# A change to a kernel

A Trainium2 kernel in raw Bass for eight cores. Each change is traced through the code before it is run; then its result is given, and at the end why.

## The inputs

From the reference program:

~~~python
kernel_name = 'mk_prb_d1_jaxref_1024_345941'
def setup_inputs(seed: int = 0):
    np.random.seed(seed)
    _w = jnp.asarray
    def _L0_attn_setup():
        import jax, jax.numpy as jnp
        import numpy as np
        from jax import lax
        D_MODEL = 1024
        N_HEADS = 8
        D_HEAD = 64
        D_INNER = N_HEADS * D_HEAD
        B, T = (4, 4096)
        LN_EPS = 1e-05
        NORM_EPS = 1e-12
        key = jax.random.key(seed)
        ks = jax.random.split(key, 6)
        s_proj = (2.0 / (D_MODEL + D_INNER)) ** 0.5
        x = jax.random.normal(ks[0], (B, T, D_MODEL), jnp.float32)
        Wq = jax.random.normal(ks[1], (D_MODEL, D_INNER), jnp.float32) * s_proj
        Wk = jax.random.normal(ks[2], (D_MODEL, D_INNER), jnp.float32) * s_proj
        Wv = jax.random.normal(ks[3], (D_MODEL, D_INNER), jnp.float32) * s_proj
        Wa = jax.random.normal(ks[4], (D_MODEL, D_INNER), jnp.float32) * s_proj
        ba = jnp.full((D_INNER,), 3.0, jnp.float32)
        Wo = jax.random.normal(ks[5], (D_INNER, D_MODEL), jnp.float32) * s_proj
        gamma = jnp.ones((D_MODEL,), jnp.float32)
        beta = jnp.zeros((D_MODEL,), jnp.float32)
        return {'x': x, 'Wq': Wq, 'Wk': Wk, 'Wv': Wv, 'Wa': Wa, 'ba': ba, 'Wo': Wo, 'gamma': gamma, 'beta': beta}
    _L0_attn_in = _L0_attn_setup()
    def _L0_ffn_setup():
        import jax, jax.numpy as jnp
        import numpy as np
        D_IN, D_HID = (1024, 4096)
        def _ternary(key, shape):
            return jax.random.randint(key, shape, -1, 2).astype(jnp.float32)
        def _tlin(x, w, s):
            return jnp.einsum('bsi,oi->bso', x, w) * s
        key = jax.random.key(seed)
        ks = jax.random.split(key, 12)
        inv = lambda fan: 1.0 / np.sqrt(fan).astype(np.float32)
        return {'x': jax.random.normal(ks[0], (4, 2048, D_IN), dtype=jnp.float32), 'w1_w': _ternary(ks[1], (D_HID, D_IN)), 'w1_s': jax.random.uniform(ks[2], (D_HID,), dtype=jnp.float32) * inv(D_IN), 'w2_w': _ternary(ks[3], (D_HID, D_IN)), 'w2_s': jax.random.uniform(ks[4], (D_HID,), dtype=jnp.float32) * inv(D_IN), 'h1_w': _ternary(ks[5], (D_HID, D_HID)), 'h1_s': jax.random.uniform(ks[6], (D_HID,), dtype=jnp.float32) * inv(D_HID), 'h2_w': _ternary(ks[7], (D_HID, D_HID)), 'h2_s': jax.random.uniform(ks[8], (D_HID,), dtype=jnp.float32) * inv(D_HID), 'w3_w': _ternary(ks[9], (D_IN, D_HID)), 'w3_s': jax.random.uniform(ks[10], (D_IN,), dtype=jnp.float32) * inv(D_HID)}
    _L0_ffn_in = _L0_ffn_setup()
    _d = {
        "L0_attn_x": _L0_attn_in["x"],
        "L0_attn_Wq": _L0_attn_in["Wq"],
        "L0_attn_Wk": _L0_attn_in["Wk"],
        "L0_attn_Wv": _L0_attn_in["Wv"],
        "L0_attn_Wa": _L0_attn_in["Wa"],
        "L0_attn_ba": _L0_attn_in["ba"],
        "L0_attn_Wo": _L0_attn_in["Wo"],
        "L0_attn_gamma": _L0_attn_in["gamma"],
        "L0_attn_beta": _L0_attn_in["beta"],
        "L0_ffn_w1_w": _L0_ffn_in["w1_w"],
        "L0_ffn_w1_s": _L0_ffn_in["w1_s"],
        "L0_ffn_w2_w": _L0_ffn_in["w2_w"],
        "L0_ffn_w2_s": _L0_ffn_in["w2_s"],
        "L0_ffn_h1_w": _L0_ffn_in["h1_w"],
        "L0_ffn_h1_s": _L0_ffn_in["h1_s"],
        "L0_ffn_h2_w": _L0_ffn_in["h2_w"],
        "L0_ffn_h2_s": _L0_ffn_in["h2_s"],
        "L0_ffn_w3_w": _L0_ffn_in["w3_w"],
        "L0_ffn_w3_s": _L0_ffn_in["w3_s"],
    }
    _x0 = _d["L0_attn_x"]
    _d["L0_attn_x"] = jax.random.normal(jax.random.fold_in(jax.random.key(seed), 1), (8, 2048, 1024), dtype=_x0.dtype)
    del _x0
    return _d
~~~

## The kernel

This version passes the check below. Parts that the changes do not touch are left out, as marked.

~~~python
import numpy as np
from contextlib import ExitStack
import concourse.bass as bass
import concourse.mybir as mybir
from concourse.bass_utils import run_bass_kernel_spmd
F32 = mybir.dt.float32
BF16 = mybir.dt.bfloat16
AF = mybir.ActivationFunctionType
ALU = mybir.AluOpType
NCORES = 8
D = 1024
DI = 512
DH = 4096
T = 2048
TH = T // 2
NT128 = TH // 128
NTT = TH // 512
NDC = D // 128
NIC = DI // 128
NHC = DH // 128
# ... lines 21 to 24 left out
N_U = NHC * NTT
N_W = NDC * NTT
NKC = NHC // 2
LAYER_PAIRS = (NHC // 2, NHC // 2, NDC // 2)
LAYER_OFF = (0, NHC // 2, NHC)
N_P = NHC + NDC // 2
N_STEP = 7
AFTER_P1, AFTER_P5, AFTER_P6, AFTER_P2, AFTER_P7, AFTER_P3, AFTER_P4 = range(1, 8)
NSLOT = 8
# ... lines 34 to 44 stand in the diff
    for _j in (RA11, RA21, RA22, RA12):
        _n[slot(_g, _j)] += 1
        SLOT_LOADS[_g, _j] = _n[slot(_g, _j)]
AT_INDEX = {ring_index(_g, _j): (_g, _j) for _g in range(2 * N_P) for _j in range(5)}
# ... lines 49 to 51 left out
LAYER_OUT = ((7, 8, 9, 10), (4, 1, 3, 6))
PIECES = ((0, 4), (4, 8), (8, 12), (12, 15), (15, 16))
NPC = len(PIECES)
# ... lines 55 to 61 stand in the diff
K_AT = (15, 17, 27, 29)
Q_AT = (19, 21, 31, 33)
V_AT = (11, 12, 13, 14, 15, 16, 17, 22)
SQ_AFTER, TK_AFTER, QK_AFTER = 3, 8, 3
# ... lines 66 to 70 left out
G_INDEX = {}
# ... lines 72 to 85 left out
N_G = len(G_INDEX)
# ... lines 87 to 89 left out
CONSTS = (("ban", NIC), ("gam", NDC), ("bet", NDC), ("s1c", NHC), ("s2c", NHC), ("hs1c", NHC),
          ("hs2c", NHC), ("s3c", NDC))
N_CONST = sum(_w for _, _w in CONSTS)
def build_program():
# ... lines 94 to 111 left out
    with ExitStack() as ctx:
        def sem(name):
            return ctx.enter_context(nc.semaphore(name))
# ... lines 115 to 133 left out
        u1_ld = sems("u1_ld", 3)
        u2_ld = sems("u2_ld", 3)
        pe_gate = sem("pe_gate")
# ... lines 137 to 142 stand in the diff
        pe_pj = sem("pe_pj")
        ac_pj = sem("ac_pj")
        ac_sp = sem("ac_sp")
# ... lines 146 to 165 left out
        pe_w = sem("pe_w")
# ... lines 167 to 172 left out
        ve_s4 = sem("ve_s4")
# ... lines 174 to 176 left out
        out_st = sems("out_st", 8)
        top = nc.sbuf_base + (-nc.sbuf_base) % 32
        def sb(name, shape, dt):
            nonlocal top
            size = 4 if dt == F32 else 2
            for n in shape[1:]:
                size *= n
            t = nc.alloc_sbuf_tensor_at(name, shape, dt, offset=top)
            top += size + (-size) % 32
            return t
# ... lines 187 to 196 left out
        ban, gam, bet, s1c, s2c, hs1c, hs2c, s3c = (col[name] for name, _ in CONSTS)
# ... lines 198 to 204 left out
        save = [sb(f"save{i}", [128, 512], F32) for i in range(2)]
        region = {}
        region_at = {}
        for r in (0, 1, 2, 3, 5, 8, 10, 4, 6, 7, 9):
            region_at[r] = top
            region[r] = sb(f"region{r}", [128, NKC * 512], BF16)
        ring_at = [ring_base + i * NKC * 256 for i in range(NSLOT)]
        w1b = [None] * 6
# ... lines 213 to 221 stand in the diff
        xn2 = sb("xn2", [128, NDC * TH], BF16)
        top = region_at[6]
        x_tm = [sb(f"xin{i}", [128, D], F32) for i in range(8)]
        top = region_at[0] + NKC * 512
        x_tm += [sb(f"xin{8 + i}", [128, D], F32) for i in range(2)]
        top = region_at[10]
        xn_tile = [sb(f"xn_tile{i}", [128, D], BF16) for i in range(8)]
        top = region_at[10] + NKC * 512
        xn_tile += [sb(f"xn_tile{8 + i}", [128, D], BF16) for i in range(2)]
        ln2_tile = [sb(f"ln2_tile{i}", [128, D], BF16) for i in range(2)]
        top = region_at[10]
        tsc = [sb(f"tscp_s{i}", [128, TH], F32) for i in range(2)]
        v_tm = sb("v_tm", [128, NT128 * DI], BF16)
        top = region_at[4]
        wp = [sb(f"wp{i}", [128, NDC * 128], BF16) for i in range(2)]
        k_sb = [sb(f"kp_s{i}", [128, TH], BF16) for i in range(2)]
        cinv = [sb(f"cinvp_s{i}", [128, TH], BF16) for i in range(2)]
        k2 = [sb(f"k2p_s{i}", [128, TH], BF16) for i in range(2)]
        top = region_at[6]
        q_sb = [sb(f"qt_q{p}", [128, TH], BF16) for p in range(NIC)]
        ktm = [sb(f"ktm_q{p}", [128, NCH * 128], BF16) for p in range(NIC)]
        top = region_at[7]
# ... lines 244 to 253 stand in the diff
        res_t = [sb(f"res_t{i}", [128, 512], F32) for i in range(4)]
        top = region_at[10]
        res_t += [sb(f"res_t{4 + i}", [128, 512], F32) for i in range(4)]
# ... lines 257 to 263 left out
        with ExitStack() as c:
            pu, pG, pH = [], [], []
# ... lines 266 to 286 left out
        layer_w = (h1_d, h2_d, w3_d)
        layer_scale = (hs1c, hs2c)
        def cols(t, c, ti):
# ... lines 290 to 295 stand in the diff
        def tile_cols(t, tt):
            return t[:, :].rearrange("q (c t) -> q c t", t=TH)[:, :, tt * 128:(tt + 1) * 128]
        def x_tile(g):
# ... lines 299 to 310 left out
        def u_loads(h, i):
            return 16 * (len(range(i % 3, NHC, 3)) * h + i // 3 + 1)
        def sync_program(sp):
# ... lines 314 to 320 left out
            for h in range(2):
# ... lines 322 to 360 left out
                sp.wait_ge(pe_w, N_STEP * (N_P * h + LAYER_OFF[2] - 1) + AFTER_P3)
# ... lines 362 to 364 left out
                for c in range(LAYER_PAIRS[2]):
                    sp.wait_ge(ve_out, N_W * h + 4 * (c + 1))
                    for q in range(4):
                        i = 4 * c + q
                        sp.dma_start(out=rows(out_d, c + LAYER_PAIRS[2] * (q // 2), q % 2),
                                     in_=res_t[i % 8][:, :]).then_inc(out_st[i % 8], 16)
# ... lines 371 to 374 left out
            for i in range(8):
                sp.wait_ge(out_st[i], 16 * 4)
        def gpsimd_program(gp):
            n = 0
            def done(op):
                nonlocal n
                op.then_inc(gp_const, 1)
# ... lines 382 to 389 stand in the diff
                             ).then_inc(u2_ld[i % 3], 16)
            def load_proj(h, j):
                name, p = PROJ[j]
                if j >= 2:
                    gp.wait_ge(pe_pj, N_G * h + G_INDEX[PROJ[j - 2] + (1,)] + 1)
                gp.dma_start(out=wp[j % 2][:, :], in_=proj_w[name][p].rearrange("q c o -> q (c o)")
                             ).then_inc(wp_ld[j % 2], 16)
            def load_weights(h, st, c, j):
                g = N_P * h + LAYER_OFF[st] + c
                before = ring_index(g, j) - NSLOT
                if before in AT_INDEX:
                    pg, pj = AT_INDEX[before]
# ... lines 402 to 409 stand in the diff
                             in_=layer_w[st][oc, :, k0:k0 + NKC, :].rearrange("p c o -> p (c o)")
                             ).then_inc(w_ld[slot(g, j)], 16)
            done(gp.memset(cc[:, 0:1], LN_EPS))
            done(gp.memset(cc[:, 1:2], 1e-24))
            done(gp.memset(ident_b[:, :], 0.0))
            done(gp.affine_select(out=ident_b[:, :], in_=ident_b[:, :], compare_op=ALU.not_equal,
# ... lines 416 to 425 left out
            gp.wait_ge(x_ld[3], 16)
            load_u(0, 0)
            gp.wait_ge(x_ld[5], 16)
            load_u(0, 1)
            gp.wait_ge(x_ld[7], 16)
            load_u(0, 2)
            for h in range(2):
# ... lines 433 to 443 stand in the diff
                    for j in range(2, len(PROJ)):
# ... lines 445 to 452 stand in the diff
                for st in range(3):
                    for c in range(LAYER_PAIRS[st]):
# ... lines 455 to 457 left out
        def tensor_program(pe):
# ... lines 459 to 478 left out
            def ln():
# ... lines 480 to 487 left out
                gate_and_value(0, 2)
                turn_xn(7)
            def turn(h, st, n):
                tt = ln_tile_at(h, st, n, LN_TURN)
                if tt is not None:
                    turn_xn(NT128 + tt)
# ... lines 494 to 508 stand in the diff
                    if h:
                        pe.wait_ge(ve_out, N_W * h)
                else:
                    pe.wait_ge(ac_pj, n - 1)
# ... lines 513 to 519 stand in the diff
                        at = {"a": A_AT, "k": K_AT, "q": Q_AT}[name][p]
                        if k in (at, at + 1):
                            ti = k - at
                            pe.wait_ge(wp_ld[j % 2], proj_loads(h, j))
                            if j == 0:
                                pe.wait_ge(ac_x2, NT128 * h + 4 * (ti + 1))
                            bank = pG[bank_g(h, G_INDEX[name, p, ti])]
# ... lines 527 to 529 left out
                            op.then_inc(pe_pj, 1)
                    if k in V_AT:
                        t = V_AT.index(k)
                        pe.wait_ge(wv_ld, 16 * (h + 1))
                        bank = pG[bank_g(h, G_INDEX["v", t])]
# ... lines 535 to 538 left out
                        op.then_inc(pe_pj, 1)
                    for p in range(NIC):
                        ti = k - K_AT[p] - SQ_AFTER
                        if ti in (0, 1):
                            pe.wait_ge(ve_k2, NIC * h + p + 1)
                            bank = pG[bank_g(h, G_INDEX["sq", p, ti])]
                            pe.matmul(bank[:, :], e2[:, :], k2[p % 2][:, ti * 512:(ti + 1) * 512],
                                      start=True, stop=True).then_inc(pe_pj, 1)
                    for p in range(NIC):
                        if k == K_AT[p] + TK_AFTER:
                            pe.wait_ge(ve_kr, NIC * h + p + 1)
                            bank = pTk[bank_g(h, G_INDEX["tk", p])]
# ... lines 551 to 554 left out
                    for p in range(NIC):
                        half = k - Q_AT[p] - QK_AFTER
                        if half in (0, 1):
# ... lines 558 to 562 left out
                            for c in range(4):
                                sl = slice((4 * half + c) * CHUNK, (4 * half + c + 1) * CHUNK)
                                dst = slice(c * CHUNK, (c + 1) * CHUNK)
                                pe.matmul(pH[0][:, dst], k_sb[p % 2][0:64, sl], q_sb[p][0:64, sl],
                                          start=True, stop=True, tile_position=(0, 0),
                                          skip_group_check=True)
                                op = pe.matmul(pH[1][:, dst], k_sb[p % 2][64:128, sl], q_sb[p][64:128, sl],
                                               start=True, stop=True, tile_position=(64, 0),
                                               skip_group_check=True)
# ... lines 572 to 599 left out
                    if 0 <= k - WO_AT < N_W:
                        j = k - WO_AT
                        dc, ti = j // NTT, j % NTT
# ... lines 603 to 606 left out
                        elif j >= 4:
                            pe.wait_ge(ve_wo, N_W * h + j - 3)
                        bank = (pG[0], pG[1], pH[0], pH[1])[j % 4]
                        for ic in range(NIC):
# ... lines 611 to 616 stand in the diff
                    op = pe.matmul(bank[:, :], w[:, kc * 128:(kc + 1) * 128],
                                   region[b][:, kc * 512:(kc + 1) * 512],
                                   start=(start and kc == 0), stop=True, skip_group_check=True)
                op.then_inc(pe_w, 1)
            def loaded(g, block):
                pe.wait_ge(w_ld[slot(g, block)], 16 * SLOT_LOADS[g, block])
            def layers(h):
                for st in range(3):
                    for c in range(LAYER_PAIRS[st]):
                        g = N_P * h + LAYER_OFF[st] + c
                        X, Y, Z = pX[g % 2], pY[g % 2], pZ[g % 2]
                        before = 3 * h + st
                        if c >= 2 and st < 2:
                            pe.wait_ge(ac_g, 4 * (NHC * h + LAYER_OFF[st] + c - 1))
                        elif c >= 2:
                            pe.wait_ge(ve_out, N_W * h + 4 * (c - 1))
                        elif st:
                            pe.wait_ge(ac_g, 4 * (NHC * h + LAYER_OFF[st]) - 3 * (1 - c))
                        elif c == 0:
                            pe.wait_ge(ve_u, N_U * (h + 1) - 1)
# ... lines 637 to 677 left out
        def vector_program(ve):
# ... lines 679 to 694 left out
            def ln_scale(g):
# ... lines 696 to 700 left out
                ve.tensor_scalar(xn_tl(g), x_tile(g), mv[:, 0:1], mv[:, 3:4],
                                 ALU.subtract, ALU.mult).then_inc(ve_sc, 1)
            def ln_scale2(g):
# ... lines 704 to 707 left out
                elif g >= NT128 + 2:
                    ve.wait_ge(pe_t2, g - 1)
                ve.tensor_scalar(ln2_tl(g), xn_tl(g), mvcol[g % NT128][:, 7:8], None, ALU.mult).then_inc(ve_ln, 1)
            def xn_back(g):
# ... lines 712 to 718 stand in the diff
                ve.wait_ge(ac_u, K + 1)
# ... lines 720 to 725 stand in the diff
                for tt in range(NT128):
                    ln_scale(tt)
                    if tt + 2 < NT128:
# ... lines 729 to 734 left out
            def ln_ahead(h, st, n):
# ... lines 736 to 743 left out
                if tt is not None:
                    xn_back(NT128 + tt)
            def slots(h):
# ... lines 747 to 752 stand in the diff
                            ve.wait_ge(ac_sp, e + 1)
                            for n in range(NCH):
                                sl = tsc[par][:, n * CHUNK:(n + 1) * CHUNK]
                                op = ve.tensor_tensor_scan(sl, sl, zeros64[:, :], 0.0, ALU.add, ALU.add)
# ... lines 757 to 761 left out
                        if k == K_AT[p] + SQ_AFTER:
                            ve.wait_ge(ac_pj, N_G * h + G_INDEX["k", p, 1] + 1)
                            ve.tensor_tensor(k2[par][:, :], k_sb[par][:, :], k_sb[par][:, :],
                                             ALU.mult).then_inc(ve_k2, 1)
                        if k == K_AT[p] + SQ_AFTER + 3:
                            ve.wait_ge(ac_pj, N_G * h + G_INDEX["sq", p, 1] + 1)
                            ve.tensor_tensor(k_sb[par][:, :], k_sb[par][:, :], rn[par][:, :],
                                             ALU.mult).then_inc(ve_kn, 1)
                            ve.wait_ge(ve_kn, e + 1)
                            ve.wait_ge(ac_ci, e + 1)
                            ve.tensor_tensor(k_sb[par][:, :], k_sb[par][:, :], cinv[par][:, :],
                                             ALU.mult).then_inc(ve_kd, 1)
# ... lines 774 to 804 left out
                    if 0 <= j < N_W:
# ... lines 806 to 808 left out
                        ve.scalar_tensor_tensor(xt, (pG[0], pG[1], pH[0], pH[1])[j % 4][:, :], 0.0, xt,
                                                ALU.bypass, ALU.add).then_inc(ve_wo, 1)
                    j = k - WO_AT
                    if 0 <= j < N_W:
                        xt = xf_t[j % 8][:, :]
                        ve.wait_ge(xf_ld[j % 8], 16 * (2 * h + j // 8 + 1))
                        ve.tensor_tensor(xt, xt, cols(xn, j // NTT, j % NTT), ALU.add).then_inc(ve_xf, 1)
                    for q in range(NPC - 1):
                        for n, name in enumerate(("T1", "T2", "T3", "T4")):
                            if k == T_AT[q] + n:
                                if q == 0 and n == 0:
                                    ve.wait_ge(ac_pj, N_G * (h + 1))
                                if q == 0 and name == "T4":
                                    ve.wait_ge(pe_o, NCH * (h + 1))
                                ve.wait_ge(ve_u, N_U * h + 4 * PIECES[q][1])
# ... lines 824 to 830 stand in the diff
            def act_sum(h, st, name, q):
                c0, c1 = PIECES[q]
                n = NPC * (3 * h + st) + q + 1
                if name == "T1":
                    op = ve.tensor_tensor(operand(st, "T1", c0, c1), operand(st, "B12", c0, c1),
                                          operand(st, "B11", c0, c1), ALU.subtract)
# ... lines 837 to 851 left out
            def sums_ahead(g):
                before = ring_index(g, RS1) - NSLOT
                if before in AT_INDEX:
# ... lines 855 to 861 stand in the diff
                ve.tensor_tensor(s1, a21, a22, ALU.add).then_inc(ve_s1, 1)
                loaded(g, RA11)
                ve.tensor_tensor(a21, a11, a21, ALU.subtract).then_inc(ve_s3, 1)
            def layers(h):
                for st in range(3):
                    for c in range(LAYER_PAIRS[st]):
                        g = N_P * h + LAYER_OFF[st] + c
                        X, Y, Z = pX[g % 2], pY[g % 2], pZ[g % 2]
                        a11, s1, a12 = (ring[slot(g, j)][:, :] for j in (RA11, RS1, RA12))
                        last = st < 2 and c == LAYER_PAIRS[st] - 1
                        oc = (c, c + LAYER_PAIRS[st])
                        def to_output(bank, q):
# ... lines 874 to 876 left out
                            ve.scalar_tensor_tensor(t, bank, s3c[:, oc[q // 2]:oc[q // 2] + 1], t,
                                                    ALU.mult, ALU.add).then_inc(ve_out, 1)
                        ve.wait_ge(ve_s1, g + 1)
                        ve.wait_ge(pe_w, N_STEP * g + AFTER_P1)
                        ve.tensor_tensor(a11, s1, a11, ALU.subtract).then_inc(ve_s2, 1)
# ... lines 882 to 940 left out
        def scalar_program(ac):
# ... lines 942 to 947 left out
            def ln_front(g):
# ... lines 949 to 951 left out
                ac.activation(mv[:, 3:4], mv[:, 2:3], AF.Exp, scale=-0.5).then_inc(ac_rs, 1)
                chain(ac.activation(mv[:, 4:5], mv[:, 2:3], AF.Exp, scale=-1.0))
                chain(ac.activation(mv[:, 6:7], mv[:, 1:2], AF.Ln, bias=cc[:, 0:1],
                                    scale=mv[:, 4:5]))
                ac.activation(mv[:, 7:8], mv[:, 6:7], AF.Exp, scale=-0.5).then_inc(ac_r2, 1)
            def xn2_back(g):
                ac.wait_ge(pe_t2, g + 1)
                for dc in range(NDC):
                    t0 = dc * TH + g % NT128 * 128
                    op = ac.activation(xn2[:, t0:t0 + 128], pT_x2[ln_bank(g)][:, dc * 128:(dc + 1) * 128],
                                       AF.Identity, bias=bet[:, dc:dc + 1], scale=gam[:, dc:dc + 1])
                op.then_inc(ac_x2, 1)
            def silu(h, k):
                oc, K = U_ORDER[U_UNIT[k][0]], N_U * h + k
                if k >= 2:
# ... lines 967 to 975 stand in the diff
                ac.wait_ge(vec_ld, 16)
                for k in range(EARLY):
                    silu(0, k)
# ... lines 979 to 985 left out
            def slots(h):
                def piece(*name):
                    idx = G_INDEX[name]
                    ac.wait_ge(pe_pj, N_G * h + idx + 1)
                    return pG[idx % 2][:, :]
                for k in range(0 if h else EARLY, SLOTS):
                    if h == 0 and 0 <= k - X2_AT - 1 < NT128:
                        xn2_back(k - X2_AT - 1)
                    for p in range(NIC):
                        e, par = NIC * h + p, p % 2
                        ti = k - A_AT[p] - 1
                        if ti in (0, 1):
                            if h and p == 0 and ti == 0:
                                for j in range(4, 8):
                                    ac.wait_ge(out_st[j], 16 * 2 * h)
                            ac.activation(tsc[par][:, ti * 512:(ti + 1) * 512], piece("a", p, ti), AF.Exp,
                                          bias=ban[:, p:p + 1], scale=-1.0).then_inc(ac_pj, 1)
                        ti = k - K_AT[p] - 1
                        if ti in (0, 1):
# ... lines 1005 to 1007 left out
                            ac.copy(k_sb[par][:, ti * 512:(ti + 1) * 512], piece("k", p, ti)).then_inc(ac_pj, 1)
                        ti = k - Q_AT[p] - 1
                        if ti in (0, 1):
                            ac.copy(q_sb[p][:, ti * 512:(ti + 1) * 512], piece("q", p, ti)).then_inc(ac_pj, 1)
                    if k - 1 in V_AT:
                        t = V_AT.index(k - 1)
                        ac.copy(v_tm[:, t * DI:(t + 1) * DI], piece("v", t)).then_inc(ac_pj, 1)
                    for p in range(NIC):
                        ti = k - K_AT[p] - SQ_AFTER - 1
                        if ti in (0, 1):
                            bank = piece("sq", p, ti)
                            chain(ac.activation(bank, bank, AF.Ln, bias=cc[:, 1:2]))
                            ac.activation(rn[p % 2][:, ti * 512:(ti + 1) * 512], bank, AF.Exp,
                                          scale=-0.5).then_inc(ac_pj, 1)
                    for p in range(NIC):
                        if k == K_AT[p] + TK_AFTER + 1:
# ... lines 1024 to 1029 stand in the diff
                            ac.wait_ge(ac_pj, N_G * h + G_INDEX["a", p, 1] + 1)
                            ac.activation(tsc[par][:, :], tsc[par][:, :], AF.Ln, bias=1.0).then_inc(ac_sp, 1)
                        if k == A_AT[p] + 4:
                            ac.wait_ge(ve_scan, e + 1)
                            ac.activation(ktm[p][:, :], tsc[par][:, :], AF.Exp, scale=-1.0)
                            ends = tsc[par][:, :].rearrange("q (n c) -> q n c", c=CHUNK)[:, :, CHUNK - 1]
                            ac.activation(cend[p][:, :], ends, AF.Exp, scale=-1.0).then_inc(ac_ce, 1)
                        if k == A_AT[p] + 6:
                            ac.wait_ge(ve_cl, e + 1)
                            if p >= 2:
                                ac.wait_ge(pe_pj, N_G * h + G_INDEX["tk", p - 2] + 1)
                            ac.activation(cinv[par][:, :], tsc[par][:, :], AF.Exp).then_inc(ac_ci, 1)
                    n = k - SC_AT - 1
                    if 0 <= n < NCH:
# ... lines 1044 to 1050 stand in the diff
                        g = N_P * h + LAYER_OFF[st] + c
                        X, Y, Z = pX[g % 2], pY[g % 2], pZ[g % 2]
                        def gelu(src, q):
                            oc = c + (NKC if q >= 2 else 0)
                            ac.activation(region[LAYER_OUT[st][q]][:, c * 512:(c + 1) * 512], src, AF.Gelu,
                                          scale=layer_scale[st][:, oc:oc + 1]).then_inc(ac_g, 1)
                        ac.wait_ge(pe_w, N_STEP * g + AFTER_P1)
                        ac.copy(Y[:, :], X[:, :]).then_inc(ac_sv, 1)
                        ln_ahead(h, st, 7 * c)
                        ac.wait_ge(pe_w, N_STEP * g + AFTER_P5)
                        if st == 2 and c:
                            ac.wait_ge(ve_out, N_W * h + 4 * c)
                        elif st or c:
                            ac.wait_ge(ac_g, 4 * (NHC * h + LAYER_OFF[st] + c) - 2)
                        else:
                            ac.wait_ge(ve_u, N_U * (h + 1))
                            for j in range(8):
                                ac.wait_ge(res_st[j], 16 * 2 * (h + 1))
                        ac.copy(save[0][:, :], Z[:, :]).then_inc(ac_sv, 1)
# ... lines 1070 to 1130 left out
~~~

## The check

Each version is built for the chip and then run in the instruction-level simulator with its race detector on. The run must end, and the outputs must be finite and agree with the reference within bounds. A version can fail by a data race, a semaphore race, a deadlock, NaN or inf, wrong values, a read of memory that it has not written, or a refusal by the build. The simulator fills memory that was never written with NaN and refuses most reads of bytes that still belong to an earlier tile. The race detector takes semaphore waits and drains, with what follows from them, as order. Queue order serves between TensorE's matmuls and transposes, except in the row-tile case below; on another engine it does not order a compute instruction's write after an earlier compute instruction's read, whatever the distance. It also counts as data races, when nothing orders them, two engines on one PSUM bank and 32-partition quadrant, reads included; two matmuls from different row tiles of one tiling mode into one bank and quadrant; and two Pool instructions in which different Q7 cores both read or both write the same 16 partitions, the cores being counted from each operand's start partition. A wait on an engine's compute instruction covers its earlier compute instructions. Most reads of SBUF or PSUM bytes last written under another tensor's name are refused, padding included.

## Change 1, to the kernel above

~~~diff
--- before.py
+++ after.py
@@ -34,11 +34,11 @@
 RS1, RA11, RA21, RA22, RA12 = range(5)
 RING_FREE = (AFTER_P6, AFTER_P6, AFTER_P7, AFTER_P4, AFTER_P3)
 def ring_index(g, j):
-    return 5 * g + 3 * (g // N_P + 1) + j
+    return 5 * (g + g // N_P + 1) + j
 def slot(g, j):
     return ring_index(g, j) % NSLOT
 def u_slot(h, j):
-    return ((5 * N_P + 3) * h + j) % NSLOT
+    return ((5 * N_P + 5) * h + j) % NSLOT
 SLOT_LOADS = {}
 _n = [0] * NSLOT
 for _g in range(2 * N_P):
@@ -55,7 +55,21 @@
 U_ORDER = [i // 2 + NKC * (i % 2) for i in range(NHC)]
 U_UNIT = [(i, ti) for ti in range(NTT) for i in range(3)]
 U_UNIT += [(i, ti) for i in range(3, NHC) for ti in range(NTT)]
-U_DONE = [max(k for k, u in enumerate(U_UNIT) if u[0] == i) + 1 for i in range(NHC)]
+W_FIRST, W_END = 4, 20
+N_WB = W_END - W_FIRST
+N_S = N_U - 2 * N_WB
+W_ORDER = [(i - (name == "P4"), name) for i in range(W_FIRST, W_END + 1)
+           for name in ("P1", "P5", "P4", "P6", "P3", "P2", "P7")]
+W_ORDER = [(i, name) for i, name in W_ORDER if W_FIRST <= i < W_END]
+W_INDEX = {step: n + 1 for n, step in enumerate(W_ORDER)}
+N_WP = len(W_ORDER)
+def by_blocks(k):
+    return 2 * W_FIRST <= k < 2 * W_END
+def plain(k):
+    return k if k < 2 * W_FIRST else k - 2 * N_WB
+U_DONE = {i: plain(max(k for k, u in enumerate(U_UNIT) if u[0] == i)) + 1
+          for i in range(NHC) if not W_FIRST <= i < W_END}
+TX_AT = (4, 5, 6, 7)
 EARLY = 3
 X2_AT = 3
 A_AT = (11, 13, 23, 25)
@@ -137,6 +151,14 @@
         pe_u = sem("pe_u")
         ac_u = sem("ac_u")
         ve_u = sem("ve_u")
+        pe_wu = sem("pe_wu")
+        ac_cy = sem("ac_cy")
+        ac_p5 = sem("ac_p5")
+        ac_si = sem("ac_si")
+        ve_us = sem("ve_us")
+        ve_tx = sem("ve_tx")
+        ve_c12 = sem("ve_c12")
+        ve_c22 = sem("ve_c22")
         wp_ld = sems("wp_ld", 2)
         wv_ld = sem("wv_ld")
         wo_ld = sem("wo_ld")
@@ -213,9 +235,14 @@
         w2b = [None] * 6
         for h in range(2):
             for j in range(3):
-                top = ring_at[u_slot(h, j)]
+                top = ring_at[u_slot(h, 2 + j)]
                 w1b[3 * h + j] = sb(f"w1b{h}_{j}", [128, NDC * 128], BF16)
                 w2b[3 * h + j] = sb(f"w2b{h}_{j}", [128, NDC * 128], BF16)
+        w_sum, w_sil = [], []
+        for h in range(2):
+            top = ring_at[u_slot(h, 0)]
+            w_sum += [sb(f"w_sum{h}_{j}", [128, 3 * 512], BF16) for j in range(2)]
+            w_sil.append(sb(f"w_sil{h}", [128, 512], F32))
         top = region_at[8]
         xn = sb("xn", [128, NDC * TH], BF16)
         top = region_at[5]
@@ -244,10 +271,11 @@
         pm = [sb(f"pm_q{p}", [128, NCH * 2 * CHUNK], BF16) for p in range(NIC)]
         top = region_at[9]
         o_sb = sb("o_sb", [128, NIC * TH], BF16)
-        wv_at = top
+        wo = sb("wo", [128, NIC * D], BF16)
+        top = region_at[9]
+        tx = [sb(f"tx{i}", [128, 4 * 512], BF16) for i in range(4)]
+        top = region_at[3] + NKC * 512
         wv = sb("wv", [128, NIC * NDC * 128], BF16)
-        top = wv_at
-        wo = sb("wo", [128, NIC * D], BF16)
         top = region_at[10]
         xf_t = [sb(f"xf_t{i}", [128, 512], F32) for i in range(8)]
         top = region_at[0]
@@ -290,6 +318,14 @@
             return t[:, c * TH + ti * 512: c * TH + (ti + 1) * 512]
         def operand(st, name, c0, c1):
             return region[LAYER_IN[st][name]][:, c0 * 512:c1 * 512]
+        def w_banks(i):
+            return pu[2 * (i % 2)][:, :], pu[3][:, :], pu[1][:, :]
+        def w_blocks(h, i):
+            w1, w2, s = w1b[3 * h + i % 3], w2b[3 * h + i % 3], w_sum[2 * h + i % 2]
+            return (w1[:, 0:512], w1[:, 512:1024], w2[:, 0:512], w2[:, 512:1024],
+                    s[:, 0:512], s[:, 512:1024], s[:, 1024:1536])
+        def x_block(c, ti):
+            return xn[:, :].rearrange("q (c t) -> q c t", t=TH)[:, 4 * c:4 * c + 4, ti * 512:(ti + 1) * 512]
         def u_out(oc, ti):
             name = ("B11", "B12", "B21", "B22")[2 * (oc // NKC) + ti]
             return operand(0, name, oc % NKC, oc % NKC + 1)
@@ -382,8 +418,10 @@
                 n += 1
                 gp.wait_ge(gp_const, n)
             def load_u(h, i):
-                if i >= 3:
-                    gp.wait_ge(pe_u, N_U * h + U_DONE[i - 3])
+                if i - 3 in U_DONE:
+                    gp.wait_ge(pe_u, N_S * h + U_DONE[i - 3])
+                elif i >= 3:
+                    gp.wait_ge(pe_wu, N_WP * h + W_INDEX[i - 3, "P4"])
                 gp.dma_start(out=w1b[3 * h + i % 3][:, :], in_=w1_d[U_ORDER[i]].rearrange("p c o -> p (c o)")
                              ).then_inc(u1_ld[i % 3], 16)
                 gp.dma_start(out=w2b[3 * h + i % 3][:, :], in_=w2_d[U_ORDER[i]].rearrange("p c o -> p (c o)")
@@ -402,8 +440,11 @@
                     gp.wait_ge(pe_w, N_STEP * pg + RING_FREE[pj])
                     if pj == RA11:
                         gp.wait_ge(ve_s4, pg + 1)
+                elif before >= 0 and before - (5 * N_P + 5) * h < 2:
+                    gp.wait_ge(pe_wu, N_WP * (h + 1))
+                    gp.wait_ge(ve_u, N_U * h + 2 * W_END)
                 elif before >= 0:
-                    gp.wait_ge(pe_u, N_U * (h + 1))
+                    gp.wait_ge(pe_u, N_S * (h + 1))
                 oc = c + (LAYER_PAIRS[st] if j in (RA21, RA22) else 0)
                 k0 = NKC if j in (RA12, RA22) else 0
                 gp.dma_start(out=ring[slot(g, j)][:, :],
@@ -433,11 +474,14 @@
                 if h:
                     gp.wait_ge(pe_w, N_STEP * (N_P * h - 1))
                     load_u(h, 0)
+                    gp.wait_ge(pe_w, N_STEP * (N_P * h - 1) + AFTER_P6)
+                    gp.wait_ge(ve_s4, N_P * h)
                     load_u(h, 1)
                     load_u(h, 2)
-                    gp.wait_ge(pe_w, N_STEP * (N_P * h - 1) + AFTER_P6)
                 load_proj(h, 0)
                 load_proj(h, 1)
+                if h:
+                    gp.wait_ge(pe_w, N_STEP * (N_P * h - 1) + AFTER_P2)
                 gp.dma_start(out=wv[:, :], in_=wv_d.rearrange("q c o -> q (c o)")).then_inc(wv_ld, 16)
                 for i in range(3, NHC):
                     load_u(h, i)
@@ -445,8 +489,7 @@
                         name, p = PROJ[j - 2]
                         if 2 * i - 4 <= {"a": A_AT, "k": K_AT, "q": Q_AT}[name][p] + 2 < 2 * i - 2:
                             load_proj(h, j)
-                    if 2 * i - 4 <= V_AT[-1] + 1 < 2 * i - 2:
-                        gp.wait_ge(pe_pj, N_G * h + G_INDEX["v", NT128 - 1] + 1)
+                    if i - 3 == W_END - 1:
                         gp.dma_start(out=wo[:, :], in_=wo_d.rearrange("q c o -> q (c o)")).then_inc(wo_ld, 16)
                     if i >= NHC - 8 and i % 2 == 0:
                         load_weights(h, 0, 0, (RA11, RA21, RA22, RA12)[(i - NHC + 8) // 2])
@@ -494,15 +537,75 @@
                     turn_x2(NT128 + tt)
             def gate_and_value(h, k):
                 (i, ti), K = U_UNIT[k], N_U * h + k
-                if k >= 2:
+                if k == 2 * W_END:
+                    pe.wait_ge(ve_u, K - 2)
+                elif k >= 2:
                     pe.wait_ge(ve_u, K - 1)
                 for wb, ld, bank, done in ((w1b[3 * h + i % 3], u1_ld[i % 3], pu[2 * (k % 2)], pe_gate),
                                            (w2b[3 * h + i % 3], u2_ld[i % 3], pu[2 * (k % 2) + 1], pe_u)):
                     pe.wait_ge(ld, u_loads(h, i))
+                    if done is pe_u and k == 2 * W_END:
+                        block_product(h, i - 1, "P4")
+                        pe.wait_ge(ve_u, K - 1)
                     for ic in range(NDC):
                         op = pe.matmul(bank[:, :], wb[:, ic * 128:(ic + 1) * 128], cols(xn, ic, ti),
                                        start=(ic == 0), stop=(ic == NDC - 1))
                     op.then_inc(done, 1)
+            def block_product(h, i, name):
+                X, Y, Z = w_banks(i)
+                a11, a12, a21, a22, s1, s2, s4 = w_blocks(h, i)
+                n = N_WB * h + i - W_FIRST
+                if name == "P1":
+                    pe.wait_ge(ve_u, N_U * h + (2 * i - 1 if i == W_FIRST else 2 * i - 2))
+                    pe.wait_ge(u1_ld[i % 3], u_loads(h, i))
+                    bank, w, x = X, a11, x_block(0, 0)
+                elif name == "P5":
+                    pe.wait_ge(ve_us, 4 * n + 1)
+                    pe.wait_ge(ve_tx, 4 * h + 1)
+                    bank, w, x = Z, s1, tx[0][:, :].rearrange("q (c t) -> q c t", t=512)
+                elif name == "P4":
+                    pe.wait_ge(ve_c22, n + 1)
+                    pe.wait_ge(ve_tx, 4 * h + 4)
+                    pe.wait_ge(u2_ld[i % 3], u_loads(h, i))
+                    bank, w, x = X, a22, tx[3][:, :].rearrange("q (c t) -> q c t", t=512)
+                elif name == "P6":
+                    pe.wait_ge(ac_cy, n + 1)
+                    pe.wait_ge(ve_us, 4 * n + 2)
+                    pe.wait_ge(ve_tx, 4 * h + 2)
+                    bank, w, x = X, s2, tx[1][:, :].rearrange("q (c t) -> q c t", t=512)
+                elif name == "P3":
+                    pe.wait_ge(ac_p5, n + 1)
+                    pe.wait_ge(ve_us, 4 * n + 4)
+                    bank, w, x = Z, s4, x_block(1, 1)
+                elif name == "P2":
+                    bank, w, x = Y, a12, x_block(1, 0)
+                else:
+                    pe.wait_ge(ve_c12, n + 1)
+                    pe.wait_ge(ve_tx, 4 * h + 3)
+                    bank, w, x = X, a21, tx[2][:, :].rearrange("q (c t) -> q c t", t=512)
+                for ic in range(4):
+                    op = pe.matmul(bank, w[:, ic * 128:(ic + 1) * 128], x[:, ic, :],
+                                   start=(ic == 0 and name in ("P1", "P5")), stop=True,
+                                   skip_group_check=True)
+                op.then_inc(pe_wu, 1)
+            def u_first(h, k):
+                i = k // 2
+                if not by_blocks(k):
+                    gate_and_value(h, k)
+                elif k % 2 == 0:
+                    block_product(h, i, "P1")
+                    block_product(h, i, "P5")
+                else:
+                    block_product(h, i, "P3")
+                    block_product(h, i, "P2")
+            def u_second(h, k):
+                i = k // 2
+                if by_blocks(k) and k % 2 == 0:
+                    if i > W_FIRST:
+                        block_product(h, i - 1, "P4")
+                    block_product(h, i, "P6")
+                elif by_blocks(k):
+                    block_product(h, i, "P7")
             def bank_g(h, idx):
                 n = N_G * h + idx
                 if idx < 2:
@@ -513,7 +616,7 @@
                 return n % 2
             def slots(h):
                 for k in range(0 if h else EARLY, SLOTS):
-                    gate_and_value(h, k)
+                    u_first(h, k)
                     if h == 0 and 0 <= k - X2_AT < NT128:
                         turn_x2(k - X2_AT)
                     for j, (name, p) in enumerate(PROJ):
@@ -611,6 +714,7 @@
                             op = pe.matmul(bank[:, :], wo[:, ic * D + dc * 128: ic * D + (dc + 1) * 128],
                                            cols(o_sb, ic, ti), start=(ic == 0), stop=(ic == NIC - 1))
                         op.then_inc(pe_wo, 1)
+                    u_second(h, k)
             def product(st, g, bank, block, of, start):
                 w, b = ring[slot(g, block)], LAYER_IN[st][of]
                 for kc in range(NKC):
@@ -712,7 +816,7 @@
                 ve.wait_ge(pe_tx, g + 1)
                 ve.tensor_copy(tile_cols(xn, g % NT128), pT_xn[ln_bank(g)][:, :]).then_inc(ve_xe, 1)
             def gated(h, k):
-                (i, ti), K = U_UNIT[k], N_U * h + k
+                (i, ti), K = U_UNIT[k], N_S * h + plain(k)
                 oc = U_ORDER[i]
                 if h and oc < 8 and oc % 2 == 0 and ti == 0:
                     ve.wait_ge(out_st[oc // 2], 16 * 2 * h)
@@ -720,6 +824,52 @@
                 ve.wait_ge(pe_u, K + 1)
                 ve.scalar_tensor_tensor(u_out(oc, ti), pu[2 * (k % 2) + 1][:, :], s2c[:, oc:oc + 1],
                                         save[k % 2][:, :], ALU.mult, ALU.mult).then_inc(ve_u, 1)
+            def block_sums_ahead(h, i):
+                a11, a12, a21, a22, s1, s2, s4 = w_blocks(h, i)
+                n = N_WB * h + i - W_FIRST
+                ve.wait_ge(u2_ld[i % 3], u_loads(h, i))
+                ve.tensor_tensor(s1, a21, a22, ALU.add).then_inc(ve_us, 1)
+                ve.wait_ge(u1_ld[i % 3], u_loads(h, i))
+                ve.wait_ge(ve_us, 4 * n + 1)
+                ve.tensor_tensor(s2, s1, a11, ALU.subtract).then_inc(ve_us, 1)
+            def block_sums(h, i):
+                a11, a12, a21, a22, s1, s2, s4 = w_blocks(h, i)
+                n = N_WB * h + i - W_FIRST
+                ve.tensor_tensor(a21, a11, a21, ALU.subtract).then_inc(ve_us, 1)
+                ve.wait_ge(ve_us, 4 * n + 2)
+                ve.tensor_tensor(s4, a12, s2, ALU.subtract).then_inc(ve_us, 1)
+            def block_c12(h, i):
+                X, Y, Z = w_banks(i)
+                ve.wait_ge(pe_wu, N_WP * h + W_INDEX[i, "P3"])
+                ve.scalar_tensor_tensor(save[1][:, :], X, 0.0, Z, ALU.bypass, ALU.add).then_inc(ve_c12, 1)
+            def block_out1(h, i):
+                X, Y, Z = w_banks(i)
+                n, oc = N_WB * h + i - W_FIRST, U_ORDER[i]
+                ve.wait_ge(pe_wu, N_WP * h + W_INDEX[i, "P7"])
+                ve.wait_ge(ac_p5, n + 1)
+                ve.scalar_tensor_tensor(save[0][:, :], X, 0.0, save[0][:, :], ALU.bypass,
+                                        ALU.add).then_inc(ve_c22, 1)
+                if oc == NHC - 8:
+                    ve.wait_ge(pe_pj, N_G * h + G_INDEX["v", NT128 - 1] + 1)
+                ve.wait_ge(ve_c22, n + 1)
+                ve.wait_ge(ac_si, 2 * n + 2)
+                ve.scalar_tensor_tensor(u_out(oc, 1), save[0][:, :], s2c[:, oc:oc + 1], save[1][:, :],
+                                        ALU.mult, ALU.mult).then_inc(ve_u, 1)
+            def block_out0(h, i):
+                X, Y, Z = w_banks(i)
+                oc = U_ORDER[i]
+                if h and oc < 8 and oc % 2 == 0:
+                    ve.wait_ge(out_st[oc // 2], 16 * 2 * h)
+                ve.wait_ge(pe_wu, N_WP * h + W_INDEX[i, "P4"])
+                ve.scalar_tensor_tensor(u_out(oc, 0), X, s2c[:, oc:oc + 1], w_sil[h][:, :],
+                                        ALU.mult, ALU.mult).then_inc(ve_u, 1)
+            def x_sum(h, n):
+                t = [t[:, :].rearrange("q (c t) -> q c t", t=512) for t in tx]
+                a, b = ((x_block(0, 1), x_block(0, 0)), (x_block(1, 1), t[0]),
+                        (x_block(1, 1), x_block(0, 1)), (x_block(1, 0), t[1]))[n]
+                if n in (1, 3):
+                    ve.wait_ge(ve_tx, 4 * h + (n + 1) // 2)
+                ve.tensor_tensor(t[n], a, b, ALU.subtract).then_inc(ve_tx, 1)
             def ln():
                 ln_stats(0)
                 ln_stats(1)
@@ -747,6 +897,13 @@
                 for k in range(0 if h else EARLY, SLOTS):
                     if h == 0 and 0 <= k - X2_AT < NT128:
                         ln_scale2(k - X2_AT)
+                    if k in TX_AT:
+                        x_sum(h, TX_AT.index(k))
+                    i = k // 2
+                    if k % 2 == 0 and W_FIRST < i <= W_END:
+                        block_out1(h, i - 1)
+                    if k % 2 and W_FIRST <= i < W_END:
+                        block_c12(h, i)
                     for p in range(NIC):
                         e, par = NIC * h + p, p % 2
                         if k == A_AT[p] + 3:
@@ -824,7 +981,14 @@
                                 act_sum(h, 0, name, q)
                     if k == S_AT:
                         sums_ahead(N_P * h)
-                    gated(h, k)
+                    if k % 2 and W_FIRST <= i + 1 < W_END:
+                        block_sums_ahead(h, i + 1)
+                    if k % 2 == 0 and W_FIRST <= i < W_END:
+                        block_sums(h, i)
+                    if k % 2 == 0 and W_FIRST < i <= W_END:
+                        block_out0(h, i - 1)
+                    if not by_blocks(k):
+                        gated(h, k)
                 ve.wait_ge(ve_u, N_U * (h + 1))
                 for name in ("T1", "T2", "T3", "T4"):
                     act_sum(h, 0, name, NPC - 1)
@@ -855,7 +1019,7 @@
                     pg, pj = AT_INDEX[before]
                     ve.wait_ge(pe_w, N_STEP * pg + RING_FREE[pj])
                 elif before >= 0:
-                    ve.wait_ge(pe_u, N_U * (g // N_P + 1))
+                    ve.wait_ge(pe_u, N_S * (g // N_P + 1))
                 a11, s1, a21, a22 = (ring[slot(g, j)][:, :] for j in (RA11, RS1, RA21, RA22))
                 loaded(g, RA21)
                 loaded(g, RA22)
@@ -967,9 +1131,26 @@
                     ac.wait_ge(ve_u, K - 1)
                 elif h and k == 0:
                     ac.wait_ge(ve_out, N_W * h)
-                ac.wait_ge(pe_gate, K + 1)
+                ac.wait_ge(pe_gate, N_S * h + plain(k) + 1)
                 ac.activation(save[k % 2][:, :], pu[2 * (k % 2)][:, :], AF.Silu,
                               scale=s1c[:, oc:oc + 1]).then_inc(ac_u, 1)
+            def block_copies(h, i):
+                X, Y, Z = w_banks(i)
+                ac.wait_ge(pe_wu, N_WP * h + W_INDEX[i, "P1"])
+                if i == W_FIRST:
+                    ac.wait_ge(ve_u, N_U * h + 2 * i)
+                ac.copy(Y, X).then_inc(ac_cy, 1)
+                ac.wait_ge(pe_wu, N_WP * h + W_INDEX[i, "P5"])
+                ac.wait_ge(ve_u, N_U * h + 2 * i - 1)
+                ac.copy(save[0][:, :], Z).then_inc(ac_p5, 1)
+            def block_silus(h, i):
+                X, Y, Z = w_banks(i)
+                oc = U_ORDER[i]
+                ac.wait_ge(pe_wu, N_WP * h + W_INDEX[i, "P2"])
+                ac.wait_ge(ve_u, N_U * h + 2 * i)
+                ac.activation(w_sil[h][:, :], Y, AF.Silu, scale=s1c[:, oc:oc + 1]).then_inc(ac_si, 1)
+                ac.wait_ge(ve_c12, N_WB * h + i - W_FIRST + 1)
+                ac.activation(save[1][:, :], save[1][:, :], AF.Silu, scale=s1c[:, oc:oc + 1]).then_inc(ac_si, 1)
             def ln():
                 for tt in range(NT128):
                     ln_front(tt)
@@ -1024,6 +1205,8 @@
                             piece("tk", p)
                             ac.wait_ge(ve_qd, NIC * h + p + 1)
                             ac.copy(ktm[p][:, :], pTk[G_INDEX["tk", p] % 2][:, :]).then_inc(ac_pj, 1)
+                    if by_blocks(k) and k % 2 == 0:
+                        block_copies(h, k // 2)
                     for p in range(NIC):
                         e, par = NIC * h + p, p % 2
                         if k == A_AT[p] + 2:
@@ -1044,7 +1227,10 @@
                         ac.wait_ge(pe_o, NCH * h + n + 1)
                         ac.copy(o_sb[:, :].rearrange("q (p t) -> q p t", t=TH)[:, :, n * CHUNK:(n + 1) * CHUNK],
                                 pH[n % 2][:, :].rearrange("q (p c) -> q p c", c=CHUNK)).then_inc(ac_o, 1)
-                    silu(h, k)
+                    if not by_blocks(k):
+                        silu(h, k)
+                    elif k % 2:
+                        block_silus(h, k // 2)
             def layers(h):
                 for st in range(3):
                     for c in range(LAYER_PAIRS[st]):
~~~

### Trace

1. Hunks in order.
 - `ring_index`, `u_slot`: five ring indices are reserved per half instead of three.
 - New `W_ORDER`, `W_INDEX`, `plain`, `by_blocks`; `U_DONE` becomes a dict.
 - Eight semaphores: `pe_wu`, `ac_cy`, `ac_p5`, `ac_si`, `ve_us`, `ve_tx`, `ve_c12`, `ve_c22`.
 - `w1b`/`w2b` move two slots on; `w_sum` and `w_sil` take the first two.
 - `tx` lies over `o_sb` and `wo`; `wv` moves to the second half of region 3.
 - `w_banks`, `w_blocks`, `x_block` name operands over `pu`, the weight tiles and `xn`.
 - Pool: new waits in `load_u` and `load_weights`; h=1 loads and `wo` reordered.
 - PE: `block_product`, `u_first`, `u_second`, and a P4 inside `gate_and_value` at k=40.
 - Vector: block sums, `block_c12`, `block_out1`, `block_out0`, `x_sum`.
 - Scalar: `block_copies`, `block_silus`.

2. Do the ring numbers agree? N_P = 32+4 = 36. At h=0, ring indices run from 5 to 5·35+5+4 = 184. At h=1, g=36 gives 190. Indices 0..4 and 185..189 are therefore free for U. `u_slot(0,0)`=0, so the sums take slots 0,1 and the weights 2,3,4. `u_slot(1,0)`=185%8=1, giving 1,2 and 3,4,5. A slot is 16·256=4096 bytes. `w_sum` is 2·3072 and `w_sil` 2048, together 8192, exactly two slots with no wrap. Closed.

3. Can a weight load overwrite live sums? RA22 of g=0 has index 8, `before`=0, so it takes the branch `gp.wait_ge(pe_wu, N_WP * (h + 1))` and `ve_u` >= 40. `block_out0(19)` raises `ve_u` to 40 and is the last reader of `w_sil`. RA12 has `before`=1, the same branch. RS1 of g=1 has `before`=2 and waits for all 32 `pe_u`. These lines order the reuse. At h=1, slots 3,4,5 last held indices 179 (g=34 RA12), 180 (g=35 RS1) and 181 (g=35 RA11). The first is covered by `N_STEP * (N_P * h - 1)`, the others by AFTER_P6 and `ve_s4`.

4. Is `wv` over region 3 safe? It is 8192 bytes at +8192, the B22 columns from 8 on. The first such U output is oc=24, i=17, ti=1. `block_out1` there waits for `G_INDEX["v", NT128 - 1]`. For h=1, `LAYER_OUT[1]` makes region 3 B21, whose last product is P2, and the load waits `+ AFTER_P2`.
 `tx` is 4·4096 = 16384 bytes, all of region 9. `wo` covers `tx[2]`, `tx[3]` and is loaded after `load_u(h,22)`, which waited for P4 of block 19, the last entry of `W_ORDER`. `o_sb` covers `tx[0]`, `tx[1]`, last read by P5 and P6 at k=38. `SC_AT` is left out, so this cannot be closed fully.

5. Algebra. With A11,A12 the halves of w1 and A21,A22 those of w2: S1=A21+A22, S2=S1-A11, S3=A11-A21, S4=A12-S2. `x_sum` gives T1=B12-B11, T2=B22-T1, T3=B22-B12, T4=B21-T2, so P4 is added. C11=P1+P2 in Y. C12=X+Z=(P1+P6)+(P5+P3). C22=X+save[0]=(P1+P6+P7)+P5. C21=X after P4. All four are right on paper. Ternary sums stay small integers, exact in bf16.

6. Does P2 really add to the copy in Y? Y=`pu[3]`; P2 has start False. The last TensorE group there is plain unit k=7, with 512 columns and start=True on its first matmul. The Trainium skill's PSUM page says Scalar writes leave the bits alone and a later matmul adds where the bit is set. P2 therefore adds. `ac_cy` is awaited by P6, earlier on the PE queue.

7. Banks for i=4: X=`pu[0]`; P1 waits `ve_u` 7, that is k=6 out of `pu[0]` and `pu[1]`. ACT writes `pu[3]` after `ve_u` 8. For i=5, X=`pu[2]`, `ve_u` 8. For i=6, X=`pu[0]`, `ve_u` 10, which `block_out0(4)` sets. Z for block i: P5 waits `ve_us` 4n+1, incremented in `block_sums_ahead(i)` after `block_c12(i-1)` on the Vector queue. At k=40 the gate goes to `pu[0]` after `ve_u` 38, P4(19) to `pu[2]`, and the up product to `pu[1]` after 39. No conflict appears.

8. In-place `a21`: s1 reads it, and s3 writes it later on the same engine. Between them `ve.wait_ge(ve_us, 4 * n + 1)` orders the pair. `save[0]` is overwritten by ACT after `ve_u` 2i-1, when `block_out1(i-1)` has read it. `save[1]` is rewritten by `block_c12(i)`, after VE's slot 2i `block_out1(i-1)`. That earlier read on the same engine is ordered because P3(i) waits `ac_p5`, which followed `ve_u` 2i-1.

9. Circular waits at slot k=2i: P5 needs sums issued at Vector slot 2i-1; ACT's copy into `save[0]` needs `ve_u` 2i-1 from `block_out1(i-1)`, which needs P7(i-1) from PE slot 2i-1. P4(i-1) needs only `ve_c22`, and `block_out0(i-1)` comes after it. P3 needs `ve_us` 4n+4, issued before `block_out0`. No cycle among the printed lines.

10. Are the new Vector operands legal? `block_out1` reads X with `save[0]`, and `block_out0` reads X with `w_sil`: one PSUM tensor each. `block_c12` reads
 `ve.scalar_tensor_tensor(save[1][:, :], X, 0.0, Z, ALU.bypass, ALU.add)`.
 X is `pu[2 * (i % 2)][:, :]`, Z is `pu[1][:, :]`. Both are matmul outputs, which only PSUM can hold. Both are [128, 512] tensor streams, not pointer scalars; the scalar here is the immediate 0.0. The Trainium skill's PSUM page allows a VectorE instruction at most one tensor input from PSUM, and says trn2 reads the second as zeros. So this operand pair breaks a hardware rule in all 16 blocks of both halves. If it ran as on the chip, C12 would lose P5+P3, and half of the gates in those blocks would be wrong.

11. Could anything nearby excuse it? The other printed two-tensor Vector operations on PSUM take one PSUM tensor: `gated` pairs `pu` with `save`, the Wo step pairs a bank with `xt`, and `to_output` pairs `bank` with `t`. The corresponding sum in `layers` is left out and cannot be used.

12. Weighing: addressing, aliasing, semaphores, bits and algebra close where printed. The certain fault is `block_c12` with two PSUM tensor inputs, static in the instruction and independent of schedule. Since every version is built for the chip first, a refusal of this instruction is the forecast. Wrong values in C12 are the second choice, if the build lets it through.

Verdict before the run: the build refuses it (chance of passing: 10 in 100).

### Result

The version was refused by the build.

~~~text
AssertionError: scalar_tensor_tensor: in0 and in1 cannot both be in PSUM; an instruction reads at most one non-scalar input from PSUM (copy one to SBUF first)
  line 1283, in build_program: block.vector(vector_program)
  line 1103, in vector_program: slots(h)
  line 906, in slots: block_c12(h, i)
  line 844, in block_c12: ve.scalar_tensor_tensor(save[1][:, :], X, 0.0, Z, ALU.bypass, ALU.add).then_inc(ve_c12, 1)
~~~

## Trying a fix

Step 10 found it: `block_c12` at line 844 passes X and Z, banks `pu[2 * (i % 2)]` and `pu[1]`, as in0 and in1. Z must reach `save[1]` first, counted by `ve_c12`. Nearby, `ac.copy(Y, X)` is unordered after the previous block's Silu read of `pu[3]`.

~~~diff
--- before.py
+++ after.py
@@ -581,5 +581,5 @@
                     bank, w, x = Y, a12, x_block(1, 0)
                 else:
-                    pe.wait_ge(ve_c12, n + 1)
+                    pe.wait_ge(ve_c12, 2 * n + 2)
                     pe.wait_ge(ve_tx, 4 * h + 3)
                     bank, w, x = X, a21, tx[2][:, :].rearrange("q (c t) -> q c t", t=512)
@@ -842,5 +842,8 @@
                 X, Y, Z = w_banks(i)
                 ve.wait_ge(pe_wu, N_WP * h + W_INDEX[i, "P3"])
-                ve.scalar_tensor_tensor(save[1][:, :], X, 0.0, Z, ALU.bypass, ALU.add).then_inc(ve_c12, 1)
+                ve.tensor_copy(save[1][:, :], Z).then_inc(ve_c12, 1)
+                ve.wait_ge(ve_c12, 2 * (N_WB * h + i - W_FIRST) + 1)
+                ve.scalar_tensor_tensor(save[1][:, :], X, 0.0, save[1][:, :], ALU.bypass,
+                                        ALU.add).then_inc(ve_c12, 1)
             def block_out1(h, i):
                 X, Y, Z = w_banks(i)
@@ -1140,4 +1143,5 @@
                 if i == W_FIRST:
                     ac.wait_ge(ve_u, N_U * h + 2 * i)
+                ac.wait_ge(ac_si, 2 * (N_WB * h + i - W_FIRST))
                 ac.copy(Y, X).then_inc(ac_cy, 1)
                 ac.wait_ge(pe_wu, N_WP * h + W_INDEX[i, "P5"])
@@ -1150,5 +1154,5 @@
                 ac.wait_ge(ve_u, N_U * h + 2 * i)
                 ac.activation(w_sil[h][:, :], Y, AF.Silu, scale=s1c[:, oc:oc + 1]).then_inc(ac_si, 1)
-                ac.wait_ge(ve_c12, N_WB * h + i - W_FIRST + 1)
+                ac.wait_ge(ve_c12, 2 * (N_WB * h + i - W_FIRST) + 2)
                 ac.activation(save[1][:, :], save[1][:, :], AF.Silu, scale=s1c[:, oc:oc + 1]).then_inc(ac_si, 1)
             def ln():
~~~

Each Vector instruction now takes one PSUM tensor. P7 and the Silu wait for `2 * n + 2`, so neither sees the bare copy of Z. The `ac_si` wait counts only earlier blocks and cannot close a cycle. The risk left is a fault the refusal hid, above all `o_sb` written over `tx[0]` and `tx[1]` while P5 or P6 of block 19 still reads them; `SC_AT` is left out, so this stays open. Chance of passing: 66 in 100.

The patched version passed the check.

The run confirms that splitting the sum cures the fault, and keeps the block products; the patched version was not run on a chip. The added `ac_si` wait was not tested alone, so a race without it stays unproven. The forecast's "so neither sees the bare copy of Z" gives the wrong reason for P7: it never reads `save[1]`, and its wait protects the Vector read of X, to which P7 adds. The `o_sb` risk rested on left-out `SC_AT`; the check reported nothing there.

## Why change 1 failed

The rule, from the Trainium skill's PSUM page and the build's own assertion, is that a VectorE instruction takes at most one tensor input from PSUM. It looks at where the operands lie, so no wait can satisfy it. Before the change `gated` kept it: ScalarE had already put the gate into `save`, and only the up product came from a bank.

On a chip. The build refuses this version, so no program exists and nothing reaches a chip.

The trace in hindsight. The forecast was right. Step 10 decided it; step 11 looked for an excuse among printed lines.

Step 7 is false in "No conflict appears". In block 5, and in each later block where no other wait happens to cover it, `ac.copy(Y, X)` writes `pu[3]` after `block_silus(i-1)` read it on ScalarE. Its P1 wait reaches only `ve_u` 2i-2, set by block i-2 (for block 5, by plain unit k=7), and for block 5 no printed line orders that write after the read. In some later slots left-out code, such as `chain`, may order it. It is likely a data race; no version without the patch's wait reached the race detector. Step 12 repeats the error where it says that the semaphores close.

Step 9 is inexact in "P4(i-1) needs only `ve_c22`": P4 also waits for `ve_tx` and `u2_ld`. The waits of that block's P5 already cover both, so no cycle follows.

Step 4 rests on left-out `LAYER_IN` for region 3 and on `SC_AT`. The refusal settled none of the ordering steps; the patched version then passed with those overlays unchanged.

To carry over. When a change adds VectorE arithmetic on matmul results, look up where each tensor input lives and count those in PSUM: two full tensors there are refused. Where an engine rewrites a bank that it read earlier, look for a wait covering that read.
